# A change to a kernel

A Trainium2 kernel in Tile. Each change is traced through the code before it is run; then its result is given, and at the end why.

## The inputs

From the reference program:

~~~python
kernel_name = 'mk_seq_preln_d1_jaxref_r4_4589a2'
~~~

The reference program's inputs, by name, type and shape:

~~~text
L0_attn_hidden_states: float32 [4, 512, 512]
L0_attn_Wq: float32 [512, 1024]
L0_attn_Wk: float32 [512, 1024]
L0_attn_Wv: float32 [512, 2048]
L0_attn_Wg: float32 [512, 2048]
L0_attn_Ws: float32 [512, 1024]
L0_attn_Wo: float32 [2048, 512]
L0_attn_g_norm_weight: float32 [128]
L0_ffn_gate_w: float32 [512, 1536]
L0_ffn_up_w: float32 [512, 1536]
L0_ffn_down_w: float32 [1536, 512]
L0_ffn_gate_scale: float32 [1536]
L0_ffn_up_scale: float32 [1536]
L0_ffn_down_scale: float32 [512]
~~~

## The kernel

This version passes the check below.

~~~python
from contextlib import ExitStack
import concourse.bass as bass
import concourse.tile as tile
from concourse import mybir
from concourse._compat import with_exitstack
from concourse.masks import make_identity
F32 = mybir.dt.float32
F32R = mybir.dt.float32r
I32 = mybir.dt.int32
AF = mybir.ActivationFunctionType
ALU = mybir.AluOpType
AX = mybir.AxisListType
P = 128
EPS = 1e-5
@with_exitstack
def kernel_body(
    ctx: ExitStack,
    tc: tile.TileContext,
    x: bass.AP,
    Wq: bass.AP,
    Wk: bass.AP,
    Wv: bass.AP,
    Wg: bass.AP,
    Ws: bass.AP,
    Wo: bass.AP,
    g_norm: bass.AP,
    gate_w: bass.AP,
    up_w: bass.AP,
    down_w: bass.AP,
    gate_scale: bass.AP,
    up_scale: bass.AP,
    down_scale: bass.AP,
    out: bass.AP,
):
    nc = tc.nc
    B, T, D = x.shape
    DK = M = 64
    DV = 128
    H = Wq.shape[1] // DK
    FF = gate_w.shape[1]
    NT = T // P
    KC = D // P
    HG = 2
    NG = H // HG
    HM = HG * M
    HV = HG * DV
    TH = T // 2
    NH = NT * HG
    NFC = FF // P
    QSCALE = DK ** -0.5
    const = ctx.enter_context(tc.tile_pool(name="const", bufs=1))
    xpool = ctx.enter_context(tc.tile_pool(name="xpool", bufs=2))
    one = ctx.enter_context(tc.tile_pool(name="one", bufs=1))
    two = ctx.enter_context(tc.tile_pool(name="two", bufs=2))
    dram = ctx.enter_context(tc.tile_pool(name="dram", bufs=1, space=bass.MemoryType.DRAM))
    ps1 = ctx.enter_context(tc.tile_pool(name="ps1", bufs=1, space=bass.MemoryType.PSUM))
    ps2 = ctx.enter_context(tc.tile_pool(name="ps2", bufs=2, space=bass.MemoryType.PSUM))
    ps3 = ctx.enter_context(tc.tile_pool(name="ps3", bufs=3, space=bass.MemoryType.PSUM))
    turn = [0]
    held = {}
    def once(step):
        left = [step]
        def run():
            if left:
                left.pop()()
        return run
    def bank(name, n=None):
        if n is None:
            n = turn[0]
            turn[0] = (n + 1) % 3
        if n in held:
            held.pop(n)()
        return ps1.tile([P, 512], F32, tag=f"bank{n}", name=name)
    ident = const.tile([P, P], F32, tag="ident", name="ident")
    make_identity(nc, ident)
    tri = const.tile([P, P], F32, tag="tri", name="tri")
    nc.gpsimd.memset(tri, 1.0)
    nc.gpsimd.affine_select(
        out=tri,
        in_=tri,
        compare_op=ALU.is_ge,
        fill=0.0,
        base=0,
        pattern=[[1, P]],
        channel_multiplier=-1,
    )
    mhalf = const.tile([P, NH], F32, tag="mhalf", name="mhalf")
    nc.gpsimd.memset(mhalf, -0.5)
    QMAX = 464.0
    NS = 2 * NFC + 1
    srow = const.tile([NS, P], F32, tag="srow", name="srow")
    scol = const.tile([P, NS], F32, tag="scol", name="scol")
    gw = scol[:, 2 * NFC : NS]
    def load_scales():
        nc.gpsimd.dma_start(srow[0:NFC, :], gate_scale.rearrange("(c p) -> c p", p=P))
        nc.gpsimd.dma_start(srow[NFC : 2 * NFC, :], up_scale.rearrange("(c p) -> c p", p=P))
        nc.gpsimd.dma_start(srow[2 * NFC : NS, :], g_norm.rearrange("(c p) -> c p", p=P))
    def scale_columns():
        pt = bank("ps_scol")
        nc.tensor.transpose(pt[:, :NS], srow, ident[:NS, :NS])
        nc.vector.tensor_copy(scol, pt[:, :NS])
    DELTA = 2.0 ** -12
    UNDER = 1.0 - 2.0 ** -13
    MATRICES = {"s": (Ws, HM), "k": (Wk, HM), "q": (Wq, HM), "g": (Wg, HV), "v": (Wv, 2 * HV), "o": (Wo, D)}
    CHUNKS = {nm: HG if nm == "o" else KC for nm in MATRICES}
    wt = {}
    split = {}
    work = []
    pace = [1]
    def other(count=None):
        for _ in range(count or pace[0]):
            if work:
                work.pop(0)[1]()
    def piece():
        while work:
            name, run = work.pop(0)
            run()
            if not name.endswith("_"):
                break
    def need(key):
        while any(name == key for name, _ in work):
            other(1)
    RAW = 1024
    raw = {}
    to_fetch = []
    for g in range(NG):
        names = [nm for nm in MATRICES if nm != "v" or g % 2 == 1]
        if g == 0:
            names = "vo"
        for nm in names:
            n = g if nm != "v" else 0 if g == 0 else (g + 1) // 2
            if nm != "v" or n < NG // 2:
                parts = max(1, CHUNKS[nm] * MATRICES[nm][1] // RAW)
                to_fetch += [(nm, n, part, CHUNKS[nm] // parts) for part in range(parts)]
    fetched = [0]
    def fetch():
        if to_fetch:
            nm, g, part, chunks = to_fetch.pop(0)
            src, width = MATRICES[nm]
            tag = f"raw{fetched[0] % 2}"
            fetched[0] += 1
            w = one.tile([P, RAW], F32, tag=tag, name=f"raw_{nm}_{g}_{part}")[:, : chunks * width]
            if nm == "o":
                rows = src[g * HV : (g + 1) * HV, :]
            else:
                rows = src[part * chunks * P : (part + 1) * chunks * P, g * width : (g + 1) * width]
            nc.sync.dma_start(
                w.rearrange("p (c n) -> p c n", c=chunks), rows.rearrange("(c p) n -> p c n", p=P)
            )
            raw.setdefault((nm, g), []).append(w)
    def fetch_first():
        fetch()
        fetch()
        for tag, names in (("og", "sk"), ("oT", "q"), ("w_o", "g")):
            if names == "g":
                load_tokens(1, x)
            w = one.tile([P, 2, RAW // 2], F32, tag=tag, name=f"raw_{names}")
            for i, nm in enumerate(names):
                src, width = MATRICES[nm]
                to = w[:, i, :] if nm != "g" else w.rearrange("p i n -> p (i n)")
                nc.sync.dma_start(
                    to.rearrange("p (c n) -> p c n", c=KC),
                    src[:, :width].rearrange("(c p) n -> p c n", p=P),
                )
                raw[nm, 0] = [to]
    def load_matrix(nm, g, first):
        words = CHUNKS[nm] * MATRICES[nm][1]
        def begin():
            wt[nm] = one.tile([P, 3, words], F32R, tag=f"w_{nm}", name=f"w_{nm}_{g}")
        if not first:
            begin()
            nc.sync.dma_start(wt[nm].bitcast(F32), split[nm, g])
            return
        scale = QSCALE if nm == "q" else 1.0
        pieces = words // 512
        def source(n):
            per = min(pieces, RAW // 512)
            return raw[nm, g][n // per][:, n % per * 512 : (n % per + 1) * 512]
        def high(n):
            if n == 0:
                begin()
            w = wt[nm]
            nc.scalar.mul(w[:, 0, n * 512 : (n + 1) * 512], source(n), UNDER * scale)
        def rest(n):
            w = wt[nm]
            cols = slice(n * 512, (n + 1) * 512)
            hi, lo = w[:, 0, cols].bitcast(F32), w[:, 1, cols].bitcast(F32)
            if scale == 1.0:
                nc.vector.tensor_tensor(w[:, 1, cols], source(n), hi, ALU.subtract)
            else:
                nc.vector.scalar_tensor_tensor(
                    w[:, 1, cols], source(n), scale, hi, ALU.mult, ALU.subtract
                )
            nc.vector.scalar_tensor_tensor(w[:, 2, cols], hi, DELTA, lo, ALU.mult, ALU.subtract)
            if (n + 1) * 512 % RAW == 0 or n + 1 == pieces:
                if g > 0 or nm == "o":
                    fetch()
            if n + 1 == pieces:
                split[nm, g] = dram.tile(
                    [P, 3, words], F32, tag=f"split_{nm}_{g}", name=f"split_{nm}_{g}"
                )
                nc.sync.dma_start(split[nm, g], w.bitcast(F32))
        def step(n):
            if n + 1 < pieces:
                high(n + 1)
            rest(n)
        work.append((nm + "_", lambda: high(0)))
        work.extend((nm, lambda n=n: step(n)) for n in range(pieces))
    steps = []
    def turned():
        return bool(work) and work[0][0][:3] == "xs_"
    def next_step():
        if steps:
            steps.pop(0)()
    stream = [dram.tile([T, D], F32, tag=f"stream_{b}", name=f"stream_{b}") for b in range(B)]
    x1 = {}
    def load_tokens(b, source, pool=one, tag="tokens"):
        x1[b] = pool.tile([P, NT, D], F32, tag=tag, name=f"x1_{b}")
        nc.sync.dma_start(x1[b], source[b].rearrange("(n p) d -> p n d", p=P))
    unscaled = []
    def scale_low():
        while unscaled:
            lo = unscaled.pop(0)
            nc.scalar.mul(lo, lo.bitcast(F32), 1.0 / DELTA)
    xs = {}
    whole = []
    def layernorm(b, which, n_bank=None, between=None):
        src = x1[b]
        dst = []
        def begin():
            dst.extend(
                xpool.tile([P, KC, T], F32R, tag=f"xs{i}", name=f"xs{which}_{b}_{i}")
                for i in range(4 - which)
            )
            xs[b] = dst
        start = (b, which) == (0, 1)
        if start:
            begin()
            whole.append(one.tile([P, KC, T], F32, tag="y", name="xn_whole"))
        stats = two.tile([P, NT, 6], F32, tag="stats", name=f"stats{which}_{b}")
        mv = two.tile([P, NT, 2], F32, tag="mv", name=f"mv{which}_{b}")
        rstd = two.tile([P, NT], F32, tag="rstd", name=f"rstd{which}_{b}")
        xn, pts = {}, {}
        def measure(n):
            nc.vector.bn_stats(stats[:, n, :], src[:, n, :])
            nc.vector.bn_aggr(mv[:, n, :], stats[:, n, :])
            nc.vector.tensor_scalar_add(rstd[:, n : n + 1], mv[:, n, 1:2], EPS)
            nc.gpsimd.tensor_tensor(rstd[:, n : n + 1], rstd[:, n : n + 1], mhalf[:, n : n + 1], ALU.pow)
        def normalise(n):
            xn[n] = two.tile([P, D], F32, tag="xn", name=f"xn{which}_{b}_{n}")
            nc.vector.tensor_scalar(
                xn[n], src[:, n, :], mv[:, n, 0:1], rstd[:, n : n + 1], ALU.subtract, ALU.mult
            )
        def transposes(n):
            pt = bank(f"ps_xn{which}_{b}_{n}", n_bank).rearrange("p (c t) -> p c t", c=KC)
            for c in range(KC):
                nc.tensor.transpose(pt[:, c, :], xn[n][:, c * P : (c + 1) * P], ident)
            hi = dst[0][:, :, n * P : (n + 1) * P]
            if start:
                nc.scalar.copy(whole[0][:, :, n * P : (n + 1) * P], pt)
            elif which == 1:
                nc.scalar.mul(hi, pt, UNDER)
            else:
                nc.scalar.copy(hi, pt)
            pts[n] = pt
        def parts(n):
            cols = slice(n * P, (n + 1) * P)
            hi, lo = dst[0][:, :, cols].bitcast(F32), dst[1][:, :, cols]
            src = whole[0][:, :, cols] if start else pts[n]
            scale_low()
            nc.vector.tensor_tensor(lo, src, hi, ALU.subtract)
            if which == 1:
                nc.vector.scalar_tensor_tensor(
                    dst[2][:, :, cols], lo.bitcast(F32), -1.0 / DELTA, hi, ALU.mult, ALU.add
                )
                unscaled.append(lo)
                if n + 1 == NT:
                    work.insert(0, (f"xs_{b}", scale_low))
        def first_parts():
            for n in range(NT):
                cols = slice(n * P, (n + 1) * P)
                nc.scalar.mul(dst[0][:, :, cols], whole[0][:, :, cols], UNDER)
            return [(f"xs_{b}", lambda n=n: parts(n)) for n in range(NT)]
        if start:
            for n in range(NT):
                measure(n)
                if n > 0:
                    normalise(n - 1)
                    transposes(n - 1)
                if n == 2:
                    between()
            normalise(NT - 1)
            transposes(NT - 1)
            return first_parts
        key = f"xn{which}_{b}_"
        todo = [(key + "m", lambda n=n: measure(n)) for n in range(NT)]
        todo.insert(2, (key + "0", lambda: normalise(0)))
        todo.insert(4, (key + "1", lambda: normalise(1)))
        at = min([i for i, (name, _) in enumerate(work) if name == "round"], default=len(work))
        work[at:at] = todo
        def step(n):
            need(key + "m")
            need(key + str(n))
            transposes(n)
            run = once(lambda: parts(n))
            held[(turn[0] - 1) % 3 if n_bank is None else n_bank] = run
            at = 0
            while at < len(work) and work[at][0] == f"xs_{b}":
                at += 1
            work.insert(at, (f"xs_{b}", run))
            if n + 2 < NT:
                work.insert(at + 1, (key + str(n + 2), lambda: normalise(n + 2)))
        def transposing():
            begin()
            steps.extend(lambda n=n: step(n) for n in range(NT))
        return transposing
    BIG = 3.0e38
    rounded = [
        dram.tile([P, 3, D], F32, tag=f"rounded_{c}", name=f"rounded_{c}") for c in range(NFC)
    ]
    to_round = [(c, m) for c in range(NFC) for m in range(3)]
    staged = []
    pieces_in = []
    def stage():
        if to_round:
            c, m = to_round.pop(0)
            cols = slice(c * P, (c + 1) * P)
            if not pieces_in:
                pieces_in.extend(one.tile([P, 2, D], F32, tag=tag, name="qw") for tag in ("raw0", "qw"))
            at = (3 * c + m) % 4
            w = pieces_in[at // 2][:, at % 2, :]
            if m < 2:
                src = (gate_w, up_w)[m][:, cols].rearrange("(c p) n -> p c n", p=P)
                nc.sync.dma_start(w.rearrange("p (c n) -> p c n", n=P), src)
            else:
                nc.sync.dma_start(w, down_w[cols, :])
            staged.append((c, m, w))
    def quantize():
        got = {}
        def first():
            c, m, w = got["w"] = staged.pop(0)
            at = one.tile([P, 2, D], F32, tag="raw1", name=f"q_{c}_{m}")
            a, t = got["a"], got["t"] = at[:, 0, :], at[:, 1, :]
            nc.vector.tensor_scalar(t.bitcast(I32), w.bitcast(I32), 0x7FFFFFFF, None, ALU.bitwise_and)
            nc.vector.tensor_scalar(a.bitcast(I32), w.bitcast(I32), 0x7F800000, None, ALU.bitwise_and)
        def second():
            a, t = got["a"], got["t"]
            stage()
            nc.vector.tensor_scalar(t, t, QMAX, BIG, ALU.is_gt, ALU.mult)
            nc.vector.scalar_tensor_tensor(a, a, 2.0 ** -6, t, ALU.max, ALU.max)
        def third():
            (c, m, w), a, t = got["w"], got["a"], got["t"]
            nc.vector.scalar_tensor_tensor(t, a, 1.5 * 2.0 ** 20, w, ALU.mult, ALU.add)
            nc.vector.scalar_tensor_tensor(w, a, -1.5 * 2.0 ** 20, t, ALU.mult, ALU.add)
            nc.sync.dma_start(rounded[c][:, m, :], w)
        return [first, second, third]
    PLACES = (
        ["w_s", "w_k", "w_q", "w_v", "w_v", "w_v", "w_v", "w_g", "w_g", "xs2", "v", "xs2"]
    )
    SHARED = {"w_v": 4, "w_g": 2}
    fw = {}
    shared = {}
    def load_ffn(c):
        tag = PLACES[c]
        if tag in SHARED:
            if tag not in shared:
                w = one.tile([P, SHARED[tag], 3, D], F32R, tag=tag, name=f"wf_{c}")
                shared[tag] = [w[:, i] for i in range(SHARED[tag])]
            w = shared[tag].pop(0)
        else:
            pool = {"xs2": xpool, "v": two}.get(tag, one)
            w = pool.tile([P, 3, D], F32R, tag=tag, name=f"wf_{c}")
        nc.sync.dma_start(w.bitcast(F32), rounded[c])
        fw[c] = [w[:, i, :] for i in range(3)]
    def products(nm, c, col0, low):
        width = MATRICES[nm][1]
        return wt[nm][:, low, c * width + col0 : c * width + col0 + P]
    class Projection:
        def __init__(self, nm, b, col0, name):
            self.nm, self.b, self.col0, self.name = nm, b, col0, name
        def main(self, to):
            self.p = ps3.tile([P, T], F32, tag="proj", name=f"ps_{self.name}")
            for i in range(2):
                for c in range(KC):
                    nc.tensor.matmul(
                        self.p, products(self.nm, c, self.col0, i), xs[self.b][i][:, c, :],
                        start=(i == 0 and c == 0), stop=(i == 1 and c == KC - 1),
                    )
            self.to = to
            nc.scalar.mul(to, self.p, 1.0 + DELTA)
        def whole(self):
            p = ps3.tile([P, T], F32, tag="proj", name=f"ps_{self.name}")
            width = MATRICES[self.nm][1]
            for c in range(KC):
                at = c * width + self.col0
                nc.tensor.matmul(
                    p, raw[self.nm, 0][0][:, at : at + P], whole[0][:, c, :],
                    start=(c == 0), stop=(c == KC - 1),
                )
            return p
        def mixed(self):
            self.m = ps3.tile([P, T], F32, tag="proj", name=f"ps_{self.name}_m")
            for c in range(KC):
                nc.tensor.matmul(
                    self.m, products(self.nm, c, self.col0, 2), xs[self.b][2][:, c, :],
                    start=(c == 0), stop=(c == KC - 1),
                )
            nc.vector.tensor_tensor(self.to, self.to, self.m, ALU.subtract)
    def project(nm, b, name, to, between=None):
        if name == f"{nm}_0_0":
            p = Projection(nm, b, 0, name).whole()
            nc.scalar.mul(to, p, QSCALE if nm == "q" else 1.0)
            if between:
                between()
            return
        p = Projection(nm, b, 0, name)
        p.main(to)
        if between:
            between()
        p.mixed()
    def project_v(b, n, name, to):
        if name == f"v_0_0_{n}":
            p = ps3.tile([P, 2 * HV], F32, tag="proj", name=f"ps_{name}")
            for c in range(KC):
                w = raw["v", 0][c // 2].rearrange("p (c n) -> p c n", c=2)
                nc.tensor.matmul(
                    p, whole[0][:, c, n * P : (n + 1) * P], w[:, c % 2, :],
                    start=(c == 0), stop=(c == KC - 1),
                )
            nc.scalar.copy(to, p)
            return
        p = ps3.tile([P, 2 * HV], F32, tag="proj", name=f"ps_{name}")
        m = ps3.tile([P, 2 * HV], F32, tag="proj", name=f"ps_{name}_m")
        for dst, which in ((p, (0, 1)), (m, (2,))):
            for i in which:
                for c in range(KC):
                    nc.tensor.matmul(
                        dst,
                        xs[b][i][:, c, n * P : (n + 1) * P],
                        wt["v"][:, i, c * 2 * HV : (c + 1) * 2 * HV],
                        start=(i == which[0] and c == 0),
                        stop=(i == which[-1] and c == KC - 1),
                    )
            if dst is p:
                nc.scalar.mul(to, p, 1.0 + DELTA)
        nc.vector.tensor_tensor(to, to, m, ALU.subtract)
    def transpose_4(src, name, n_bank=None):
        pt = bank(name, n_bank).rearrange("p (n t) -> p n t", n=NT)
        for n in range(NT):
            s = src[:, n, :] if len(src.shape) == 3 else src[:, n * P : (n + 1) * P]
            nc.tensor.transpose(pt[:, n, :], s, ident)
        return pt
    def diagonal_blocks(lT, rT, name):
        if name[0] == "a":
            pa = [ps2.tile([P, T], F32, tag="acc", name=f"ps_{name}_{h}") for h in range(HG)]
        else:
            pa = [bank(f"ps_{name}_{h}") for h in range(HG)]
        pa = [p.rearrange("p (n t) -> p n t", n=NT) for p in pa]
        for n in range(NT):
            cols = slice(n * P, (n + 1) * P)
            for h in range(HG):
                rows = slice(h * M, (h + 1) * M)
                nc.tensor.matmul(pa[h][:, n, :], lT[rows, cols], rT[rows, cols], start=True, stop=True)
        blocks = []
        for h in range(HG):
            a = one.tile([P, NT, P], F32, tag=f"a{h}", name=f"{name}_{h}")
            nc.vector.tensor_tensor(a, pa[h], tri.unsqueeze(1).to_broadcast([P, NT, P]), ALU.mult)
            blocks.append(a)
        return blocks
    def states(left, right, right0, width, name):
        pt = bank(name)[:, : (NT - 1) * width].rearrange("p (n w) -> p n w", w=width)
        for n in range(NT - 1):
            for h in range(HG):
                nc.tensor.matmul(
                    pt[h * M : (h + 1) * M, n, :],
                    left[:, n, h * M : (h + 1) * M],
                    right[:, n, right0 + h * width : right0 + (h + 1) * width],
                    start=True,
                    stop=True,
                )
        return pt
    def add_up(state, pt):
        nc.vector.tensor_copy(state[:, 0, :], pt[:, 0, :])
        for n in range(1, NT - 1):
            nc.vector.tensor_tensor(state[:, n, :], pt[:, n, :], state[:, n - 1, :], ALU.add)
    both_v = {}
    class Heads:
        def __init__(self, g, b):
            self.u, self.g, self.b = f"{g}_{b}", g, b
            self.v0 = g % 2 * HV
            self.sg = []
            self.y = {}
        def slots(self):
            self.eT = one.tile([P, T], F32, tag="eT", name=f"eT_{self.u}")
            project("s", self.b, f"s_{self.u}", self.eT)
            nc.vector.tensor_scalar(self.eT, self.eT, 32.0, -32.0, ALU.min, ALU.max)
            nc.scalar.activation(self.eT, self.eT, AF.Exp)
            self.rzT = one.tile([P, T], F32, tag="rzT", name=f"rzT_{self.u}")
        def keys(self, between):
            self.kT = one.tile([P, T], F32, tag="kT", name=f"kT_{self.u}")
            project("k", self.b, f"k_{self.u}", self.kT, between)
        def queries(self, between):
            self.qT = one.tile([P, T], F32, tag="qT", name=f"qT_{self.u}")
            project("q", self.b, f"q_{self.u}", self.qT, between)
        def values(self, n):
            if n == 0:
                both_v[self.b] = two.tile([P, NT, 2 * HV], F32, tag="v", name=f"v_{self.u}")
            project_v(self.b, n, f"v_{self.u}_{n}", both_v[self.b][:, n, :])
        def running_sum(self):
            self.z = one.tile([P, T], F32, tag="th", name=f"z_{self.u}")
            nc.vector.tensor_tensor_scan(self.z, self.eT, self.eT, 0.0, ALU.add, ALU.max)
            nc.scalar.activation(self.rzT, self.z, AF.Ln)
            nc.scalar.activation(self.rzT, self.rzT, AF.Exp, scale=-1.0)
        def inverse(self):
            nc.vector.scalar_tensor_tensor(self.z, self.z, -1.0, self.rzT, ALU.mult, ALU.mult)
            nc.vector.scalar_tensor_tensor(self.rzT, self.z, 2.0, self.rzT, ALU.add, ALU.mult)
        def turn_e(self):
            pt = transpose_4(self.eT, f"ps_e_{self.u}")
            self.e = one.tile([P, NT, HM], F32, tag="e", name=f"e_{self.u}")
            nc.scalar.copy(self.e, pt)
        def turn_k(self):
            pt = transpose_4(self.kT, f"ps_kn_{self.u}")
            self.kn = one.tile([P, NT, HM], F32, tag="kn", name=f"kn_{self.u}")
            nc.scalar.copy(self.kn, pt)
        def key_states(self):
            pt = states(self.kn, self.e, 0, M, f"ps_sk_{self.u}")
            self.sk = one.tile([P, NT - 1, M], F32, tag="sk", name=f"sk_{self.u}")
            add_up(self.sk, pt)
        def query_key(self):
            self.a = diagonal_blocks(self.kT, self.qT, f"a_{self.u}")
        def slot_scores(self):
            pok = ps2.tile([P, T], F32, tag="acc", name=f"ps_ok_{self.u}")
            for n in range(1, NT):
                cols = slice(n * P, (n + 1) * P)
                for h in range(HG):
                    rows = slice(h * M, (h + 1) * M)
                    nc.tensor.matmul(
                        pok[rows, cols], self.sk[rows, n - 1, :], self.qT[rows, cols],
                        start=(n == 1), stop=False,
                    )
            for n in range(NT):
                for h in range(HG):
                    rows = slice(h * M, (h + 1) * M)
                    nc.tensor.matmul(
                        pok[rows, n * P : (n + 1) * P],
                        self.e[:, n, rows],
                        self.a[h][:, n, :],
                        start=False,
                        stop=(n == NT - 1),
                    )
            self.okT = one.tile([P, T], F32, tag="kn", name=f"okT_{self.u}")
            nc.vector.tensor_tensor(self.okT, pok, self.rzT, ALU.mult)
        def softmax(self):
            pt = transpose_4(self.okT, f"ps_okn_{self.u}")
            pt = pt.rearrange("p n (h m) -> p (n h) m", m=M)
            mx = two.tile([P, NH], F32, tag="mx", name=f"mx_{self.u}")
            nc.vector.tensor_reduce(mx, pt, AX.X, ALU.max)
            self.ok = one.tile([P, NH, M], F32, tag="ok", name=f"ok_{self.u}")
            nc.vector.tensor_tensor(
                self.ok, pt, mx.unsqueeze(2).to_broadcast([P, NH, M]), ALU.subtract
            )
        def softmax_exp(self):
            nc.scalar.activation(self.ok, self.ok, AF.Exp)
            self.sm = two.tile([P, NH], F32, tag="sm", name=f"sm_{self.u}")
        def softmax_sum(self):
            nc.vector.tensor_reduce(self.sm, self.ok, AX.X, ALU.add)
            nc.vector.scalar_tensor_tensor(self.sm, self.sm, EPS, self.sm, ALU.mult, ALU.mult)
        def value_states(self):
            pt = states(self.e, both_v[self.b], self.v0, DV, f"ps_sv_{self.u}")
            self.sv = one.tile([P, NT - 1, DV], F32, tag="sv", name=f"sv_{self.u}")
            add_up(self.sv, pt)
        def slot_weights(self):
            ok = self.ok.rearrange("p (n h) m -> p n (h m)", h=HG)
            pt = transpose_4(ok, f"ps_w_{self.u}")
            self.wT = one.tile([P, T], F32, tag="kn", name=f"wT_{self.u}")
            nc.vector.tensor_tensor(self.wT, pt.rearrange("p n t -> p (n t)"), self.rzT, ALU.mult)
        def weight_slot(self):
            self.bb = diagonal_blocks(self.eT, self.wT, f"b_{self.u}")
        def read_out(self):
            po = [
                ps2.tile([P, NT, DV], F32, tag="acc", name=f"ps_ov_{self.u}_{h}") for h in range(HG)
            ]
            for n in range(1, NT):
                for h in range(HG):
                    rows = slice(h * M, (h + 1) * M)
                    nc.tensor.matmul(
                        po[h][:, n, :],
                        self.wT[rows, n * P : (n + 1) * P],
                        self.sv[rows, n - 1, :],
                        start=(n == 1),
                        stop=False,
                    )
            for h in range(HG):
                for n in range(NT):
                    nc.tensor.matmul(
                        po[h][:, n, :],
                        self.bb[h][:, n, :],
                        both_v[self.b][:, n, self.v0 + h * DV : self.v0 + (h + 1) * DV],
                        start=False,
                        stop=(n == NT - 1),
                    )
            self.og = one.tile([P, HG, NT, DV], F32, tag="og", name=f"og_{self.u}")
            rs = two.tile([P, HG, NT], F32, tag="rs", name=f"rs_{self.u}")
            for h in range(HG):
                nc.scalar.activation(self.og[:, h], po[h], AF.Square)
                nc.vector.tensor_reduce(rs[:, h, :], self.og[:, h], AX.X, ALU.add)
            nc.vector.scalar_tensor_tensor(
                rs, rs, 1.0 / DV, self.sm.rearrange("p (n h) -> p h n", h=HG), ALU.mult, ALU.add
            )
            nc.gpsimd.tensor_tensor(rs, rs, mhalf.rearrange("p (h n) -> p h n", h=HG), ALU.pow)
            self.po, self.rs = po, rs
        def scale_output(self):
            nc.vector.tensor_tensor(
                self.og[:, 0], self.po[0], self.rs[:, 0].unsqueeze(2).to_broadcast([P, NT, DV]), ALU.mult
            )
        def scale_other(self):
            for n in range(NT):
                nc.scalar.activation(
                    self.og[:, 1, n, :], self.po[1][:, n, :], AF.Copy, scale=self.rs[:, 1, n : n + 1]
                )
        def gate_main(self, h):
            self.sg.append(one.tile([P, T], F32, tag=f"sg{h}", name=f"sg_{self.u}_{h}"))
            self.pg = Projection("g", self.b, h * DV, f"g_{self.u}_{h}")
            if self.u == "0_0":
                nc.scalar.copy(self.sg[h], self.pg.whole())
            else:
                self.pg.main(self.sg[h])
        def gate_mixed(self, h):
            self.pg.mixed()
        def gate_silu(self, h):
            nc.scalar.activation(self.sg[h], self.sg[h], AF.Silu)
        def turn_output(self, h, n_bank=None):
            if h == 0:
                self.oT = one.tile([P, 3, HG, T], F32R, tag="oT", name=f"oT_{self.u}")
            pt = transpose_4(self.og[:, h], f"ps_oT_{self.u}_{h}", n_bank)
            nc.vector.scalar_tensor_tensor(
                self.sg[h], pt.rearrange("p n t -> p (n t)"), gw, self.sg[h],
                ALU.mult, ALU.mult,
            )
        def high_output(self, h):
            nc.scalar.mul(self.oT[:, 0, h, :], self.sg[h], UNDER)
        def split_output(self, h):
            hi, lo, less = (self.oT[:, i, h, :] for i in range(3))
            nc.vector.tensor_tensor(lo, self.sg[h], hi.bitcast(F32), ALU.subtract)
            nc.vector.scalar_tensor_tensor(
                less, lo.bitcast(F32), -1.0 / DELTA, hi.bitcast(F32), ALU.mult, ALU.add
            )
        def low_output(self, h):
            lo = self.oT[:, 1, h, :]
            nc.scalar.mul(lo, lo.bitcast(F32), 1.0 / DELTA)
        def project_output(self, n):
            name = f"ps_o_{self.u}_{n}"
            p = ps3.tile([P, D], F32, tag="proj", name=name)
            m = ps3.tile([P, D], F32, tag="proj", name=name + "_m")
            for dst, which in ((p, (0, 1)), (m, (2,))):
                for i in which:
                    for h in range(HG):
                        nc.tensor.matmul(
                            dst,
                            self.oT[:, i, h, n * P : (n + 1) * P],
                            wt["o"][:, i, h * D : (h + 1) * D],
                            start=(i == which[0] and h == 0),
                            stop=(i == which[-1] and h == HG - 1),
                        )
            if n == 0:
                self.y_all = one.tile([P, NT, D], F32, tag="y", name=f"y_{self.u}")
            y = self.y_all[:, n, :]
            nc.scalar.mul(y, p, 1.0 + DELTA)
            self.y[n] = y, m
        def add_output(self, n):
            y, m = self.y.pop(n)
            nc.vector.tensor_tensor(y, y, m, ALU.subtract)
            nc.gpsimd.dma_start(stream[self.b][n * P : (n + 1) * P, :], y, accum_op=ALU.add)
    def exp_and_log():
        nc.scalar.preload_act_table_set("natural_log_exp_and_others")
    def first_unit():
        X = Heads(0, 0)
        def between():
            for nm in "skqv":
                load_matrix(nm, 0, True)
            for item in [item for item in work if item[0] in ("s_", "k_", "q_")]:
                work.remove(item)
                item[1]()
            X.values(0)
        parts = layernorm(0, 1, between=between)
        for _ in range(7):
            piece()
        transposing = layernorm(1, 1)
        X.values(1)
        work.extend(parts())
        load_matrix("g", 0, True)
        other(3)
        X.slots()
        other(1)
        X.keys(X.running_sum)
        other(2)
        X.queries(None)
        X.turn_e()
        X.turn_k()
        other(2)
        X.values(2)
        other(1)
        X.key_states()
        X.inverse()
        X.values(3)
        fetch()
        fetch()
        load_matrix("o", 0, True)
        other(1)
        transposing()
        next_step()
        other(2)
        X.query_key()
        next_step()
        other(3)
        X.gate_main(0)
        piece()
        X.slot_scores()
        X.value_states()
        next_step()
        next_step()
        X.softmax()
        X.softmax_exp()
        other(2)
        X.gate_main(1)
        X.slot_weights()
        X.gate_silu(0)
        X.gate_silu(1)
        exp_and_log()
        X.weight_slot()
        X.softmax_sum()
        need("xs_0")
        piece()
        X.read_out()
        return X
    def attention(g, b, before, load, gated):
        X = Heads(g, b)
        even = g % 2 == 0
        small = other if even or b > 1 or pace[0] > 1 else piece
        def output(n):
            before.project_output(n)
            before.add_output(n)
        def early_step():
            if not any(name.endswith("_m") for name, _ in work):
                next_step()
        need(f"xs_{b}")
        need("s")
        X.slots()
        load("s")
        if not even:
            early_step()
        before.scale_output()
        need("k")
        def running_sum():
            before.scale_other()
            X.running_sum()
            small()
        X.keys(running_sum)
        load("k")
        if not even:
            early_step()
        need("q")
        X.queries(other if even or turned() else None)
        load("q")
        X.turn_e()
        if even:
            X.turn_k()
            next_step()
            if turned():
                other(1)
            need("v")
            X.values(0)
            X.values(1)
            before.turn_output(0)
            before.high_output(0)
            before.turn_output(1)
            before.high_output(1)
            X.key_states()
            X.inverse()
            X.query_key()
            other()
            X.values(2)
            before.split_output(0)
            before.low_output(0)
            other()
            next_step()
            X.values(3)
            before.split_output(1)
            before.low_output(1)
            other()
            next_step()
        else:
            before.turn_output(0)
            X.turn_k()
            before.turn_output(1)
            before.high_output(0)
            before.high_output(1)
            X.query_key()
            X.key_states()
            before.split_output(0)
            before.split_output(1)
            X.inverse()
            if work and work[0][0] == "o":
                other()
        need("g")
        X.gate_main(0)
        if not even:
            before.low_output(0)
            before.low_output(1)
        X.gate_mixed(0)
        if even:
            other()
            next_step()
        elif work and work[0][0] == "o":
            other()
        X.gate_main(1)
        X.gate_mixed(1)
        load("g")
        if even:
            load("v")
        gated()
        X.gate_silu(0)
        X.gate_silu(1)
        exp_and_log()
        X.slot_scores()
        X.value_states()
        X.softmax()
        if not turned():
            small()
        need("o")
        before.project_output(0)
        X.softmax_exp()
        before.add_output(0)
        before.project_output(1)
        X.slot_weights()
        before.add_output(1)
        X.softmax_sum()
        next_step()
        output(2)
        output(3)
        load("o")
        X.weight_slot()
        small()
        if even or b > 1 or steps:
            other()
        next_step()
        X.read_out()
        return X
    def project_split(w, b, name):
        pp = ps3.tile([P, T], F32, tag="proj", name=name)
        for c in range(KC):
            for k in range(2):
                nc.tensor.matmul(
                    pp,
                    w[:, c * P : (c + 1) * P],
                    xs[b][k][:, c, :],
                    start=(c == 0 and k == 0),
                    stop=(c == KC - 1 and k == 1),
                )
        return pp
    KEPT = 3
    def ffn_hidden(b, c):
        u = f"{b}_{c}"
        gs = scol[:, c : c + 1]
        us = scol[:, NFC + c : NFC + c + 1]
        pg = project_split(fw[c][0], b, f"ps_fg_{u}")
        act = one.tile([P, T], F32, tag=("th", "kn")[c % 2], name=f"act_{u}")
        nc.scalar.activation(act, pg, AF.Silu, scale=gs)
        pu = project_split(fw[c][1], b, f"ps_fu_{u}")
        h = one.tile([P, T], F32, tag=("a0", "a1")[c % 2], name=f"h_{u}")
        nc.vector.scalar_tensor_tensor(h, pu, us, act, ALU.mult, ALU.mult)
        at = c - NFC + KEPT if b == B - 1 else -1
        tag = ("w_o", "og", "oT")[at] if at >= 0 else ("raw0", "raw1")[c % 2]
        both = one.tile([P, 2, T], F32R, tag=tag, name=f"both_{u}")
        hi, lo = both[:, 0, :], both[:, 1, :]
        nc.scalar.copy(hi, h)
        nc.vector.tensor_tensor(lo, h, hi.bitcast(F32), ALU.subtract)
        return hi, lo
    def ffn_down(b, chunks, sums, dsc):
        def end(n):
            y = two.tile([P, D], F32, tag="xn", name=f"y_{b}_{n}")
            nc.vector.tensor_tensor(y, sums[n], dsc, ALU.mult)
            nc.vector.tensor_tensor(x1[b][:, n, :], x1[b][:, n, :], y, ALU.add)
            nc.sync.dma_start(out[b, n * P : (n + 1) * P, :], x1[b][:, n, :])
        def product(n, chunk):
            c, parts = chunk
            for k in range(2):
                nc.tensor.matmul(
                    sums[n],
                    parts[k][:, n * P : (n + 1) * P],
                    fw[c][2],
                    start=(c == 0 and k == 0),
                    stop=(c == NFC - 1 and k == 1),
                )
        for ns in ((2, 3), (0,), (1,)):
            for n in ns:
                for chunk in chunks[:-1]:
                    product(n, chunk)
            for n in ns:
                product(n, chunks[-1])
                if chunks[-1][0] == NFC - 1:
                    end(n)
    EVERY = {
        mybir.EngineType.PE,
        mybir.EngineType.DVE,
        mybir.EngineType.Activation,
        mybir.EngineType.Pool,
        mybir.EngineType.SP,
    }
    with tc.manual_schedule(engines=EVERY):
        blocks = x[0].rearrange("(n p) d -> p n d", p=P)
        x1[0] = two.tile([P, NT, D], F32, tag="v", name="x1_0")
        for n in range(NT):
            nc.sync.dma_start(x1[0][:, n, :], blocks[:, n, :])
        exp_and_log()
        fetch_first()
        for b in range(2):
            nc.sync.dma_start(stream[b], x[b])
        load_scales()
        units = [(g, b) for b0 in range(0, B, 2) for g in range(NG) for b in (b0, b0 + 1)]
        before = first_unit()
        scale_columns()
        to_come = [3 * NFC]
        transposing = []
        for i, (g, b) in enumerate(units[1:], 1):
            def load(nm):
                after = (i + 1 + 2 * (nm == "v")) // 2 * 2
                if b == B - 1 and after == len(units):
                    for c, tag in enumerate(PLACES):
                        if tag == f"w_{nm}":
                            load_ffn(c)
                elif nm == "o":
                    if b % 2 == 0:
                        load_matrix("o", g, i < len(units) // 2)
                elif b % 2 == 1 and after < len(units):
                    n = units[after][0]
                    load_matrix(nm, n // 2 if nm == "v" else n, after < len(units) // 2)
            def gated():
                pace[0] = 1 + (pace[0] > 1 and i > 1)
                if g == NG - 2 and b % 2 == 1:
                    transposing[:] = [layernorm(*((2, 1) if b == 1 else (0, 2)))]
                elif g == NG - 1 and b % 2 == 0:
                    transposing[0]()
                elif (g, b) == (NG - 1, 1):
                    need("xs_2")
                    transposing[0] = layernorm(3, 1)
            if (g, b) == (NG // 2, 0):
                for later in (2, 3):
                    nc.sync.dma_start(stream[later], x[later])
            if (g, b) == (NG - 2, 0):
                load_tokens(2, x)
            if (g, b) == (NG - 2, 2):
                load_tokens(0, stream)
            if (g, b) == (0, 2):
                transposing[0]()
                assert not to_fetch
                for _ in range(3):
                    stage()
            if b > 1:
                for _ in range(min(0 if units[i] == (0, 2) else 2 if g % 2 else 4 if b == 2 else 3, to_come[0])):
                    work += [("round", f) for f in quantize()]
                    to_come[0] -= 1
            pace[0] = 2 if i == 1 or (g, b) in ((0, 2), (NG - 1, 0), (NG - 1, 2)) else 1
            if g % 2:
                if not turned():
                    piece()
                while work and work[0][0][:2] in ("xs", "xn") and b % 2:
                    other(1)
                if (g, b) == (NG - 1, 1):
                    load_tokens(3, x)
            else:
                other(1)
                other(1)
            before = attention(g, b, before, load, gated)
        dsc = one.tile([P, D], F32, tag="qT", name="dsc")
        nc.sync.dma_start(dsc, down_scale.partition_broadcast(P))
        while work:
            other()
        assert not to_round and not staged
        for c in range(NFC):
            if c not in fw:
                load_ffn(c)
        assert not work and not steps
        prev, kept = None, []
        for b in range(B):
            need(f"xs_{b}")
            for c in range(NFC):
                if c > 1:
                    other(2)
                h = ffn_hidden(b, c)
                if b == 0 and c == 0:
                    before.scale_output()
                    before.scale_other()
                if b == 0 and 0 < c < 3:
                    before.turn_output(c - 1, 2)
                    before.high_output(c - 1)
                    before.split_output(c - 1)
                    before.low_output(c - 1)
                if b == 0 and 2 < c < 3 + NT:
                    before.project_output(c - 3)
                    before.add_output(c - 3)
                if c == 1 and b + 1 < B:
                    load_tokens(b + 1, stream, *((two, "v"), (one, "tokens"), (one, "y"))[b])
                if c == 2 and b + 1 < B:
                    layernorm(b + 1, 2, 2)()
                if prev is not None:
                    pb, pc, parts = prev
                    if pc == 0:
                        sums = [
                            ps2.tile([P, D], F32, tag="acc", name=f"ps_fd_{pb}_{n}") for n in range(2)
                        ]
                        sums += [bank(f"ps_fe_{pb}_{n}", n) for n in range(2)]
                    if pb == B - 1 and pc >= NFC - KEPT:
                        kept.append((pc, parts))
                    else:
                        ffn_down(pb, [(pc, parts)], sums, dsc)
                if c > 5:
                    next_step()
                prev = (b, c, h)
        ffn_down(B - 1, kept + [(c, h)], sums, dsc)
_INS = [
    "L0_attn_hidden_states",
    "L0_attn_Wq",
    "L0_attn_Wk",
    "L0_attn_Wv",
    "L0_attn_Wg",
    "L0_attn_Ws",
    "L0_attn_Wo",
    "L0_attn_g_norm_weight",
    "L0_ffn_gate_w",
    "L0_ffn_up_w",
    "L0_ffn_down_w",
    "L0_ffn_gate_scale",
    "L0_ffn_up_scale",
    "L0_ffn_down_scale",
]
_OUTS = [((4, 512, 512), "float32")]
def kernel(**inputs):
    import numpy as _np
    import concourse.bacc as _bacc
    import concourse.tile as _tile
    from concourse import mybir as _mybir
    from concourse.bass_utils import run_bass_kernel_spmd as _run
    nc = _bacc.Bacc("TRN2", target_bir_lowering=False, num_devices=1)
    arrays, args = {}, []
    for name in _INS:
        a = _np.ascontiguousarray(inputs[name])
        arrays[f"in_{name}_dram"] = a
        args.append(nc.dram_tensor(f"in_{name}_dram", a.shape, _mybir.dt.from_np(a.dtype), kind="ExternalInput").ap())
    for i, (shape, dtype) in enumerate(_OUTS):
        dt = _mybir.dt.from_np(_np.dtype(dtype))
        args.append(nc.dram_tensor(f"out_{i}_dram", shape, dt, kind="ExternalOutput").ap())
    with _tile.TileContext(nc) as tc:
        kernel_body(tc, *args)
    r = _run(nc, [arrays], core_ids=[0])
    got = tuple(r.results[0][f"out_{i}_dram"] for i in range(len(_OUTS)))
    return got[0]
~~~

## The check

Each version is built for the chip and then run in the instruction-level simulator with its race detector on. The run must end, and the outputs must be finite and agree with the reference within bounds. A version can fail by a data race, a semaphore race, a deadlock, NaN or inf, wrong values, a read of memory that it has not written, or a refusal by the build. The simulator fills memory that was never written with NaN and refuses most reads of bytes that still belong to an earlier tile. Tile gives a tile its slot at its first write; tiles of one tag take their slots in the order in which the code first writes them, while other ready work may be reordered; a deadlock over slots is found when the kernel is built. The race detector takes semaphore waits and drains, with what follows from them, as order. Queue order serves between TensorE's matmuls and transposes, except in the row-tile case below; on another engine it does not order a compute instruction's write after an earlier compute instruction's read, whatever the distance. It also counts as data races, when nothing orders them, two engines on one PSUM bank and 32-partition quadrant, reads included; two matmuls from different row tiles of one tiling mode into one bank and quadrant; and two Pool instructions in which different Q7 cores both read or both write the same 16 partitions, the cores being counted from each operand's start partition. A wait on an engine's compute instruction covers its earlier compute instructions. Most reads of SBUF or PSUM bytes last written under another tensor's name are refused, padding included.

## Change 1, to the kernel above

~~~diff
--- before.py
+++ after.py
@@ -648,10 +648,10 @@
         def low_output(self, h):
             lo = self.oT[:, 1, h, :]
             nc.scalar.mul(lo, lo.bitcast(F32), 1.0 / DELTA)
-        def project_output(self, n):
+        def project_output(self, n, in_bank=False):
             name = f"ps_o_{self.u}_{n}"
             p = ps3.tile([P, D], F32, tag="proj", name=name)
-            m = ps3.tile([P, D], F32, tag="proj", name=name + "_m")
+            m = bank(name + "_m") if in_bank else ps3.tile([P, D], F32, tag="proj", name=name + "_m")
             for dst, which in ((p, (0, 1)), (m, (2,))):
                 for i in which:
                     for h in range(HG):
@@ -714,16 +714,16 @@
         next_step()
         other(3)
         X.gate_main(0)
-        piece()
         X.slot_scores()
         X.value_states()
         next_step()
         next_step()
         X.softmax()
         X.softmax_exp()
-        other(2)
+        other(1)
         X.gate_main(1)
         X.slot_weights()
+        other(1)
         X.gate_silu(0)
         X.gate_silu(1)
         exp_and_log()
@@ -731,14 +731,16 @@
         X.softmax_sum()
         need("xs_0")
         piece()
+        piece()
         X.read_out()
         return X
     def attention(g, b, before, load, gated):
         X = Heads(g, b)
         even = g % 2 == 0
         small = other if even or b > 1 or pace[0] > 1 else piece
+        first = pace[0] > 1 and even and b == 1
         def output(n):
-            before.project_output(n)
+            before.project_output(n, n == 2)
             before.add_output(n)
         def early_step():
             if not any(name.endswith("_m") for name, _ in work):
@@ -754,7 +756,10 @@
         def running_sum():
             before.scale_other()
             X.running_sum()
-            small()
+            if first:
+                other(1)
+            else:
+                small()
         X.keys(running_sum)
         load("k")
         if not even:
@@ -781,14 +786,12 @@
             other()
             X.values(2)
             before.split_output(0)
-            before.low_output(0)
+            next_step()
+            other()
+            X.values(3)
             other()
             next_step()
-            X.values(3)
             before.split_output(1)
-            before.low_output(1)
-            other()
-            next_step()
         else:
             before.turn_output(0)
             X.turn_k()
@@ -804,9 +807,8 @@
                 other()
         need("g")
         X.gate_main(0)
-        if not even:
-            before.low_output(0)
-            before.low_output(1)
+        before.low_output(0)
+        before.low_output(1)
         X.gate_mixed(0)
         if even:
             other()
@@ -837,13 +839,15 @@
         X.softmax_sum()
         next_step()
         output(2)
+        small()
         output(3)
         load("o")
         X.weight_slot()
-        small()
         if even or b > 1 or steps:
             other()
         next_step()
+        if turned():
+            other(1)
         X.read_out()
         return X
     def project_split(w, b, name):
~~~

### Trace

1. Hunks in order.
 - `project_output(self, n, in_bank=False)`: `m` may come from `bank(...)` (ps1 tags bank0–2) instead of ps3 tag `proj`.
 - `first_unit`: one `piece()` removed, `other(2)` split around `gate_main(1)`/`slot_weights`, and one more `piece()` before `read_out`.
 - `first` flag; `output(2)` uses a bank; the between of `keys` runs `other(1)` when `first`.
 - Even branch: `low_output` leaves the split area, and `next_step`/`other` are reordered.
 - `low_output(0/1)` runs after `gate_main(0)` for both parities (oT plane 1).
 - `small()` moves between `output(2)` and `output(3)`, before `load("o")`. A `turned()` pop is added before `read_out`.

2. Sizes. KC=4, HM=128 and HV=256, so s, k and q have 1 piece each, g has 2, v has 4, o has 2. The quantize quotas (0,3,2,2,4,3,2,2,…) reach 3·12=36 at g=6, b=3 with NG=8, which fits 12 `PLACES`. All engines are under manual schedule, so emission order matters: a tile whose last reader is emitted after its slot's next writer can deadlock the build.

3. First unit by hand. After `between`, work is s,k,q,v_,v×4, and seven pieces drain it. `layernorm(1,1)` adds m0,m1,n0,m2,n1,m3; then xs_0×4 and g_,g,g. `other(3)`, `(1)`, `(2)`, `(2)`, `(1)` leave xs_0(3),g_,g,g. Loading o and `other(1)` run parts(3), which inserts its scale_low. Step 0 puts r0,n2 in front and `other(2)` takes them; step 1 gives r1,n3, and `other(3)` takes r1,n3 and that scale_low. Left: g_,g,g,o_,o,o.

4. Does dropping `piece()` hurt? Steps 2 and 3 put r2,r3 in front. The first `other(1)` runs r2. `slot_weights` lands on step 2's bank and pops an already spent run. The second `other(1)` runs r3, which inserts an xs_1 scale_low. `weight_slot` then takes step 3's bank, already read. First `piece()`: that scale_low. Second: g_ and g. What remains is g,o_,o,o, exactly what the old order left. The raw s and k in tag `og` were split long before `read_out` writes `og`.

5. Unit (0,1), pace 2. Two `other(1)` run g and o_, so raw g under tag `w_o` has its last reader before `w_o` is begun. `first` is true: the between of `keys` runs one o, and the between of `queries` runs o and s_. Then `other()` runs s,k_; the next k,q_; the one after values(3) runs q. Are begin() calls late enough? w_s begins after `slots`, w_k after `keys`, w_q after `queries`. Fetches are triggered by completions in unchanged FIFO order, so each `raw[nm, g]` exists when read. Both o pieces precede `need("o")`. After loads g and v, three pops take g_,g,g, leaving v_,v×4 as before.

6. Can the moved `small()` pop `o_` and swap `wt["o"]` before `output(3)`? `load("o")` comes after `output(3)`, and the earlier `need("o")` empties the pending o items. No o item can be in work at that point.

7. What if work is empty there? In (2,0) the old code popped o_ then o; now only `other()` pops o_, leaving o,o. Unit (2,1) opens with `other(1)` twice, which drains both. At odd g with b=0, (1,0) ends with o_,o,o as before, its v pieces being used up by the same four pops.

8. The bank for `m`. `bank()` first runs any held parts for that number, then allocates [P,512] F32, one bank, equal to [P, D]. Every other bank tile has its reader emitted directly after it. `add_output(2)` reads `m` directly after `project_output(2, True)`, with no bank call between. Later bank numbers shift by one, and `held[(turn[0] - 1) % 3 …]` follows the counter. Round robin reaches the older held bank first, so parts(2) cannot run after the final scale_low. The FFN's explicit banks 0–2 may only pop spent runs.

9. Operands: `m` is written by PE and read by VectorE as the single PSUM input of `tensor_tensor`. Dropping one ps3 tile only relieves that pool.

10. `low_output` moved. Plane 1 is written by `split_output`, `less` reads the unscaled lo inside the same call, and both splits precede `gate_main(0)`. `project_output(0)` reads oT after the gates, so both scalings precede it. Tile tracks these reads and writes across engines.

11. (7,0) with the new pop. Work m0…m3: piece m0; rs m1,n0; small m2,n1; `next_step` forces m3 and runs step 0; the moved `small()` runs r0,n2. After load o, `other()` runs o_,o; step 1 gives r1,n3,o; the new pop takes r1. Unit (7,1) is no longer `turned()`, so `piece()` runs n3. Is x1[2] fully read before `load_tokens(3, x)` takes tag `tokens`? Yes, n2 and n3 are emitted. Step 2, r2, step 3 and r3 follow through `early_step`, and `need("xs_2")` clears the final scale_low.

12. (0,2): steps 0–3 are placed by the `next_step` calls, with `other` after step 1 taking r1,n3. If `slot_weights` pops r3 through the bank, scale_low goes to the front and the pair is taken by the moved `small()`. `to_fetch` is empty by (0,2), since o's last piece is done by (7,1).

13. Rounds: counted over the b>1 units together, at no unit's end has the new code popped fewer items than before, so `rounded[c]` is still written before `load_ffn(c)`. `while work: other()` drains the rest; layernorm(0,2)'s four steps end in (7,3).

14. Forecast: no failure found. The riskiest new access is `m` in a shared bank, closed by `if n in held: held.pop(n)()` and the immediate `add_output(2)`. A remaining risk is some queue count in later units not run by hand, such as a cycle over slots.

Verdict before the run: it passes the check (chance of passing: 88 in 100).

### Result

The version passed the check.

## Why change 1 passed

A near version deadlocked:

~~~text
DeadlockException: Deadlock detected!
Tile ps_o_7_3_2_m_11855 (needed by I-11860, InstMatmult from kernel.py::658) is waiting for a slot of tag 'bank1' of pool 'ps1' (bufs=1); all of that tag's slots are held by ps_fe_0_1_11663.
If the tiles on a line above must be live at the same time, raise bufs= for their tag or give some of them another tag.
  line 1057, in kernel: with _tile.TileContext(nc) as tc:
~~~

From that version to this one:

~~~diff
--- before.py
+++ after.py
@@ -649,8 +649,8 @@
             lo = self.oT[:, 1, h, :]
             nc.scalar.mul(lo, lo.bitcast(F32), 1.0 / DELTA)
-        def project_output(self, n):
+        def project_output(self, n, in_bank=False):
             name = f"ps_o_{self.u}_{n}"
             p = ps3.tile([P, D], F32, tag="proj", name=name)
-            m = bank(name + "_m") if n == 2 else ps3.tile([P, D], F32, tag="proj", name=name + "_m")
+            m = bank(name + "_m") if in_bank else ps3.tile([P, D], F32, tag="proj", name=name + "_m")
             for dst, which in ((p, (0, 1)), (m, (2,))):
                 for i in which:
@@ -741,5 +741,5 @@
         first = pace[0] > 1 and even and b == 1
         def output(n):
-            before.project_output(n)
+            before.project_output(n, n == 2)
             before.add_output(n)
         def early_step():
~~~

The easiest break was the `project_output` calls outside `attention`. In the feed-forward loop, with `b == 0` and `2 < c < 3 + NT`, `before.project_output(c - 3)` runs for n = 0 to 3, so n = 2 falls at c = 5.

By then c = 1 has made `sums += [bank(f"ps_fe_{pb}_{n}", n) for n in range(2)]`. These take bank0 and bank1 until `end(n)` reads them after chunk `NFC - 1`, far later in the code.

The near version chose the bank by `if n == 2` inside `project_output`, so the tail call took one too. The message shows it: `ps_o_7_3_2_m` waits for tag 'bank1', held by `ps_fe_0_1`. The matmuls that would finish those sums are emitted after the waiting one under `tc.manual_schedule`, so the slot cannot come free.

The passing version has `in_bank=False` as default. Only `output` inside `attention` passes `n == 2`; the tail call stays on `ps3` tag "proj". Within `attention`, `before.add_output(n)` reads `m` directly after, and no long-lived `ps_fe` tile exists yet.

The rule, from the message and the code: with `bufs=1`, a tile cannot take a slot if its holder's last use is, or waits for, an instruction emitted later than the tile's first write on the same engine in the fixed order.

On a chip. No chip run of this version is shown, and a pass in the simulator leaves that open.

The trace in hindsight. The forecast was right, but the trace did not examine the call that decides it. Step 8 came nearest, with the bank lifetimes in `attention`.

Step 8 is false in "Every other bank tile has its reader emitted directly after it". The two `ps_fe` banks are taken when `pc == 0` and read by `end` only after `pc == NFC - 1`; layernorm's `pt` is read by a deferred `parts`. Step 8 looked at the feed-forward banks only for held runs, not for the `project_output(c - 3)` call beside them.

Step 14 names the immediate `add_output(2)` as the closing line; in the tail that call also follows at once, yet the near version deadlocked. The default `in_bank=False` closes it.

The pass settles step 14's open doubt about slot cycles for this build. Step 12 leaves its `slot_weights` branch as an "If".

To carry over. When a helper's temporary moves to a shared single-slot PSUM tag, check every caller of the helper, and at each call list which tiles of that tag are still awaiting a later read in the fixed emission order.
